# Group norm and two chained attention layers over 32 images

A Trainium2 kernel in raw Bass, and a series of changes to it. Each change is traced through the code, then its result is given.

The kernel runs 32 images through a group-normed attention layer with a residual and then a second attention layer, as two lanes of score tiles laid out in numbered slots. Each engine walks the slots in order: PE makes projections, scores, attention sums and transposes; ACT makes exponents, fp16 heads and copies; DVE makes row maxima, tails, reciprocals and additions; Pool makes lane 0's probability rows, `h32` and most splits; SP loads, transposes by DMA and stores. The `Steps` tables give the slot of every per-image step and, for `QK`, `QK_SPLIT` and `W`, the count its semaphore has after it. Weight setup stands between slots, counted on `setup_pe` and `setup_dve`, and a product runs once the operands it reads are counted. Most per-image buffers have two parities, while `bank_w` and `bank_t` are single PSUM banks handed from reader to next writer by counts such as `w_tailed` and `qk_out`.

## The inputs

The reference program's inputs, by name, type and shape:

~~~text
x: float32 [32, 128, 32, 32]
L0_conv_gn_w: float32 [128]
L0_conv_gn_b: float32 [128]
L0_conv_qkv_w: float32 [384, 128]
L0_conv_qkv_b: float32 [384]
L0_conv_proj_w: float32 [128, 128]
L0_conv_proj_b: float32 [128]
L1_conv_Wq: float32 [16, 128]
L1_conv_bq: float32 [16]
L1_conv_Wk: float32 [16, 128]
L1_conv_bk: float32 [16]
L1_conv_Wv: float32 [128, 128]
L1_conv_bv: float32 [128]
L1_conv_gamma: float32 [1]
~~~

## The kernel

This version passes the check below. Parts that the changes do not touch are left out, as marked.

~~~python
from contextlib import ExitStack
import math
import concourse.bass as bass
from concourse import mybir
F32 = mybir.dt.float32
F16 = mybir.dt.float16
ALU = mybir.AluOpType
ACT = mybir.ActivationFunctionType
AX = mybir.AxisListType
IMAGES = 32
C = 128
N = 1024
HALF = 512
TILES = N // C
PER_HALF = TILES // 2
CQK = C // 8
GROUP = C // 32
EPS = 1e-5
W_UP = 64.0
P_UP = 4096.0
BN = 6
RING = 4
VW = C + 2
GN_STEPS = 7
ROOT_STEPS = 4
K_SIDE, Q_SIDE = 1, 0
PARTS = (K_SIDE, K_SIDE, Q_SIDE, Q_SIDE)
TURNED = (slice(0, C), slice(C, 2 * C))
X_BUFS = 3
PAIRED = 2
SWING, ATTEND, ADD = (1, 0), 3, 4
FIRST_SLOT = -16
SETUP_QK, SETUP_V, SETUP_FOLD, SETUP_QK1, SET_UP = -8, -5, (0, 1), 2, 3
BIASED = -6
def start0(n):
    return n * TILES // 2 if n < PAIRED else (n - PAIRED // 2) * TILES
def start1(n):
    early = start0(PAIRED) + 1 + n * TILES
    return early if n < IMAGES - PAIRED else start1(IMAGES - PAIRED - 1) + TILES + (n - IMAGES + PAIRED) * TILES // 2
LAST_SLOT = start1(IMAGES - 1) + TILES // 2 + ADD
class Tile:
    def __init__(self, layer, n, t, lane, slot):
        self.layer, self.n, self.t, self.lane, self.slot = layer, n, t, lane, slot
        self.p = n % 2
def tiles_of_lane(lane):
    tiles = []
    for layer, start, paired in ((0, start0, range(PAIRED)), (1, start1, range(IMAGES - PAIRED, IMAGES))):
        for n in range(IMAGES):
            for t in range(TILES):
# ... lines 50 to 57 left out
LANES = [tiles_of_lane(lane) for lane in range(2)]
TILE_AT = [{tile.slot: tile for tile in tiles} for tiles in LANES]
class Steps:
    def __init__(self, *parts, first={}):
        steps = [(offset(n) if callable(offset) else start0(n) + offset, n, part)
                 for n in range(IMAGES) for part, offset in enumerate(first.get(n, parts))]
        steps.sort(key=lambda step: step[0])
        self.number = {step[1:]: i + 1 for i, step in enumerate(steps)}
        self.slots = {}
        for slot, n, part in steps:
            self.slots.setdefault(slot, []).append((Image(n), part))
    def at(self, slot):
        return self.slots.get(slot, [])
    def count(self, n, part):
        return self.number[n, part]
class Image:
    def __init__(self, n):
        self.n, self.p = n, n % 2
    def at_least(self, n):
        return self.n >= n
LOADS = Steps(-16)
LOADS_LEFT = -11
STATS = Steps(-12, -11, first={1: (-11, -11), 2: (-9, -9)})
GN = Steps(-10, -9, first={2: (-8, -7)})
ROOT, H_FULL = Steps(-8, first={1: (-9,), 2: (-6,)}), Steps(-7, first={1: (-8,), 2: (-5,)})
H_HEAD, H_TAIL = Steps(-7, first={2: (-5,)}), Steps(-6, first={1: (-7,), 2: (-4,)})
X_BIAS = Steps(-5, first={0: (2,), 1: (1,), 2: (0,), 3: (-4,)})
QK = Steps(-5, -4, -3, 0, first={0: (-5, -4, -3, -1), 1: (-4, -3, -2, -1), 2: (-4, -3, -2, 0)})
QK_SPLIT = Steps(-4, -3, -2, 1, first={0: (-5, -4, -3, -1), 1: (-3, -2, -1, 0), 2: (-3, -2, -1, 1)})
H_TAIL_FIRST = -6
V_SLOTS = {0: (1, 2), 1: (-1, 0)}
QK1_SLOTS = {0: (6, 7), 1: (8, 11), IMAGES - 1: (10, 11)}
V1_SLOTS = {0: (10, 11), 1: (9, 10), IMAGES - 1: (13, 14)}
V, QK1, V1 = (0, 1), (2, 3), (4, 5)
W = Steps(0, 1, 11, 15, 12, 14,
          first={n: V_SLOTS.get(n, (0, 1)) + QK1_SLOTS.get(n, (11, 15)) + V1_SLOTS.get(n, (12, 14))
                 for n in (0, 1, IMAGES - 1)})
QK1_COPY = Steps(12, 16, first={n: tuple(slot + 1 for slot in QK1_SLOTS[n]) for n in QK1_SLOTS})
X1_BIAS = Steps(15, first={0: (9,), IMAGES - 1: (12,)})
STORE = Steps(lambda n: start1(n) + 9, lambda n: start1(n) + 13,
              first={n: (lambda n: start1(n) + 6, lambda n: start1(n) + 8)
                     for n in range(IMAGES - PAIRED, IMAGES)})
def every_slot(body, first, end=LAST_SLOT + 1):
    for slot in range(first, end):
        body(slot)
def build(nc, x, gn_w, gn_b, qkv_w, qkv_b, proj_w, proj_b, Wq, bq, Wk, bk, Wv, bv, gamma, out):
    ctx = ExitStack()
    with ctx:
        def sb(name, shape, dt=F32):
            return ctx.enter_context(nc.sbuf_tensor(name, shape, dt))
        def ps(name, shape):
            return ctx.enter_context(nc.psum_tensor(name, shape, F32))
        def sem(name):
            return ctx.enter_context(nc.semaphore(name))
# ... lines 112 to 145 left out
        h32 = sb("h32", [C, N])
        h_head = sb("h_head", [C, 2, N], F16)
        h_tail = sb("h_tail", [C, 2, N], F16)
        qk32 = sb("qk32", [C, 2, 2, HALF])
        qk_head = sb("qk_head", [C, 2, 2, N], F16)
        qk_tail = sb("qk_tail", [C, 2, 2, N], F16)
        v_head = sb("v_head", [C, 2, TILES, VW], F16)
        v_tail = sb("v_tail", [C, 2, TILES, C], F16)
        x1 = sb("x1", [C, 2, N])
        x1b = sb("x1b", [C, 2, N])
        qk1 = sb("qk1", [C, 2, 3, HALF], F16)
        qk1_masked = sb("qk1_masked", [C, HALF], F16)
        v1_head = sb("v1_head", [C, 2, TILES, VW], F16)
        v1_tail = sb("v1_tail", [C, 2, TILES, C], F16)
        y = sb("y", [C, 2, HALF])
        prob = sb("prob", [C, 2, N])
        rows = [sb(f"rows{l}", [C, 2, 2, N], F16) for l in range(2)]
        nmax = [sb(f"nmax{l}", [C, TILES]) for l in range(2)]
        ebias = sb("ebias", [C, TILES])
        rinv = [sb(f"rinv{l}", [C, TILES]) for l in range(2)]
        normal = [sb(f"normal{l}", [C, C]) for l in range(2)]
        pt = [sb(f"pt{l}", [C, RING, 2 * TILES, C], F16) for l in range(2)]
        scores = [ps(f"scores{l}", [C, N]) for l in range(2)]
        mixed = [ps(f"mixed{l}", [C, HALF]) for l in range(2)]
        bank_t, bank_w = (ps(f"bank_{b}", [C, HALF]) for b in "tw")
        w_qkv_loaded = sem("w_qkv_loaded")
        w_loaded = sem("w_loaded")
# ... lines 173 to 217 left out
        def swings(tile):
            return 16 * (tile.i // RING + 1)
        def qk_bank(im, j):
            if im.n == 0 and j in (1, 2):
                return scores[1][:, (j - 1) * HALF:j * HALF]
            return bank_t[:, :] if im.n else bank_w[:, :]
        def two_before(tile):
            return LANES[tile.lane][tile.i - 2] if tile.i >= 2 else None
        @block.sync
        def _(sp):
            col = lambda v: v.rearrange("(p a) -> p a", a=1)
            def load_x(im):
                if im.at_least(X_BUFS):
                    sp.wait_ge(x_biased, im.n - X_BUFS + 1)
                    sp.wait_ge(h32_done, im.n - X_BUFS + 1)
                    sp.wait_ge(h_head_done, im.n - X_BUFS + 1)
                sp.dma_start(x_raw[:, im.n % X_BUFS, :], x_img[im.n]).then_inc(x_loaded[im.n % X_BUFS], 16)
            def store_y(im, h):
                sp.wait_ge(y_done, im.n * TILES + PER_HALF * (h + 1))
                sp.dma_start(out_img[im.n, :, h * HALF:(h + 1) * HALF], y[:, h, :]).then_inc(y_stored[h], 16)
            def swing(tile):
# ... lines 239 to 244 left out
                sp.dma_start_transpose(pt[l][:, i % RING, :, :],
                                       rows[l][:, i % 2, :, :].rearrange("p s n -> p (s n)")
                                       ).then_inc(swung[l][i % RING], 16)
            def body(slot):
                for im, _ in LOADS.at(slot):
                    load_x(im)
                if tile := TILE_AT[0].get(slot - SWING[0]):
                    swing(tile)
                for im, h in STORE.at(slot):
                    store_y(im, h)
                if tile := TILE_AT[1].get(slot - SWING[1]):
                    swing(tile)
# ... lines 257 to 268 left out
            for h in range(2):
                sp.wait_ge(y_stored[h], 16 * IMAGES)
        @block.gpsimd
        def _(pool):
# ... lines 273 to 283 left out
            nc.gpsimd.affine_select(out=gm, in_=gm, compare_op=ALU.is_ge, fill=0.0, base=GROUP - 1,
                                    pattern=[[GROUP, C // GROUP], [0, GROUP]],
                                    channel_multiplier=-1).then_inc(consts_made, 1)
            nc.gpsimd.memset(v_head[:, :, :, C:VW], 1.0).then_inc(consts_made, 1)
            nc.gpsimd.memset(v1_head[:, :, :, C:VW], 1.0).then_inc(consts_made, 1)
            def stand_apart():
                pool.sem_inc(waited, 1)
            def head_row0(tile):
                pool.wait_ge(exped[0], tile.i + 1)
                stand_apart()
                if early := two_before(tile):
                    pool.wait_ge(swung[0][early.i % RING], swings(early))
                    stand_apart()
                nc.gpsimd.tensor_scalar(rows[0][:, tile.i % 2, 0, :], prob[:, tile.i % 2, :], 1.0, 1.0, ALU.mult,
                                        ALU.mult).then_inc(row_headed[0], 1)
            def tail_row0(tile):
                pool.wait_ge(row_headed[0], tile.i + 1)
                nc.gpsimd.tensor_tensor(rows[0][:, tile.i % 2, 1, :], prob[:, tile.i % 2, :],
                                        rows[0][:, tile.i % 2, 0, :], ALU.subtract).then_inc(row_tailed[0], 1)
            def gn_root_out(im):
                s = im.n * ROOT_STEPS
# ... lines 305 to 317 left out
                pool.wait_ge(gn_root, s + 3)
                nc.gpsimd.tensor_tensor(gs[:, 5:6], gnb[:, 0:1], gs[:, 7:8], ALU.subtract).then_inc(gn_root, 1)
            def h_full(im):
                pool.wait_ge(gn_root, im.n * ROOT_STEPS + ROOT_STEPS)
                stand_apart()
                nc.gpsimd.tensor_scalar(h32[:, :], x_raw[:, im.n % X_BUFS, :], gs[:, 4:5], gs[:, 5:6], ALU.mult,
                                        ALU.add).then_inc(h32_done, 1)
            def h_tail_out(im):
                pool.wait_ge(h_head_done, im.n + 1)
                pool.wait_ge(h32_done, im.n + 1)
                nc.gpsimd.tensor_tensor(h_tail[:, im.p, :], h32[:, :], h_head[:, im.p, :],
                                        ALU.subtract).then_inc(h_tail_done, 1)
            def x_bias(im):
                if im.n == 0:
                    pool.wait_ge(setup_dve, DVE_BIAS)
                if im.at_least(2):
                    pool.wait_ge(x1_done, im.n * TILES - TILES)
                    stand_apart()
                nc.gpsimd.tensor_scalar(xb[:, im.p, :], x_raw[:, im.n % X_BUFS, :], bias0[:, 0:1], 1.0, ALU.add,
                                        ALU.mult).then_inc(x_biased, 1)
            def x1_bias(im):
                pool.wait_ge(x1_done, im.n * TILES + TILES)
                stand_apart()
                if im.at_least(2):
                    pool.wait_ge(y_done, im.n * TILES - TILES)
                    stand_apart()
                nc.gpsimd.tensor_scalar(x1b[:, im.p, :], x1[:, im.p, :], gam_bv[:, 0:1], 1.0,
                                        ALU.add, ALU.mult).then_inc(x1_biased, 1)
            def qk_split(im, j):
                s, h = PARTS[j], j % 2
                part = (slice(None), im.p, s, slice(h * HALF, (h + 1) * HALF))
                pool.wait_ge(qk_out, QK.count(im.n, j))
                stand_apart()
                if im.n == 1 and j == 0:
                    pool.wait_ge(qk_tailed, 4)
                    stand_apart()
                nc.gpsimd.tensor_scalar(qk_head[part], qk32[:, s, h, :], 1.0, 1.0, ALU.mult,
                                        ALU.mult).then_inc(qk_headed, 1)
                pool.wait_ge(qk_headed, QK_SPLIT.count(im.n, j))
                nc.gpsimd.tensor_tensor(qk_tail[part], qk32[:, s, h, :], qk_head[part],
                                        ALU.subtract).then_inc(qk_tailed, 1)
            def body(slot):
                for im, _ in ROOT.at(slot):
                    gn_root_out(im)
                for im, _ in H_FULL.at(slot):
                    h_full(im)
                for im, _ in H_TAIL.at(slot):
                    if im.n:
                        h_tail_out(im)
                for im, _ in X1_BIAS.at(slot):
                    x1_bias(im)
                for im, _ in X_BIAS.at(slot):
                    x_bias(im)
                for im, j in QK_SPLIT.at(slot):
                    if im.n:
                        qk_split(im, j)
                if tile := TILE_AT[0].get(slot):
                    head_row0(tile)
                    tail_row0(tile)
            every_slot(body, FIRST_SLOT)
        @block.scalar
        def _(act):
            col = lambda v: v.rearrange("(p a) -> p a", a=1)
            def exponent0(tile):
                act.wait_ge(ebiased, tile.i + 1)
                if tile.i >= 2:
                    act.wait_ge(row_tailed[0], tile.i - 1)
                nc.scalar.activation(prob[:, tile.i % 2, :], scores[0][:, :], ACT.Exp,
                                     bias=ebias[:, tile.i % TILES:tile.i % TILES + 1], scale=1.0).then_inc(exped[0], 1)
            def exponent1(tile):
                act.wait_ge(maxed[1], tile.i + 1)
                nc.scalar.activation(scores[1][:, :], scores[1][:, :], ACT.Exp,
                                     bias=nmax[1][:, tile.i % TILES:tile.i % TILES + 1],
                                     scale=1.0).then_inc(exped[1], 1)
            def head_row1(tile):
                if early := two_before(tile):
                    act.wait_ge(swung[1][early.i % RING], swings(early))
                act.wait_ge(exped[1], tile.i + 1)
                nc.scalar.activation(rows[1][:, tile.i % 2, 0, :], scores[1][:, :], ACT.Copy,
                                     scale=P_UP).then_inc(row_headed[1], 1)
            def norm(tile):
                l = tile.lane
                act.wait_ge(inverted[l], tile.i + 1)
                nc.scalar.activation(normal[l][:, :], mixed[l][:, 0:C], ACT.Copy,
                                     scale=rinv[l][:, tile.i % TILES:tile.i % TILES + 1]).then_inc(normed[l], 1)
            def qk_copy_out(im, j):
                s, h = PARTS[j], j % 2
                act.wait_ge(qk_made, QK.count(im.n, j))
                if im.at_least(1):
                    act.wait_ge(qk_tailed, QK_SPLIT.count(im.n - 1, j))
                bias, scale = (b_q, C ** -0.5 / W_UP) if s == Q_SIDE else (b_k, 1.0 / W_UP)
                nc.scalar.activation(qk32[:, s, h, :], qk_bank(im, j), ACT.Identity, bias=bias[:, 0:1],
                                     scale=scale).then_inc(qk_out, 1)
            def qk1_mask_out(im, h):
                act.wait_ge(w_made, W.count(im.n, QK1[h]))
                nc.scalar.activation(qk1_masked[:, :], bank_w[:, :], ACT.Identity, bias=b1_masked[:, h:h + 1],
                                     scale=masks[:, h:h + 1]).then_inc(qk1_headed, 1)
            def qk1_copy(im, h):
                act.wait_ge(w_tailed, W.count(im.n, QK1[h]))
                queries, copy = ((slice(64, 128), slice(0, 64)), (slice(0, 64), slice(64, 128)))[h]
                nc.scalar.activation(qk1[copy, im.p, 2, :], qk1[queries, im.p, h, :],
                                     ACT.Copy).then_inc(qk1_copied, 1)
            def h_head_out(im):
                act.wait_ge(gn_root, im.n * ROOT_STEPS + ROOT_STEPS)
                if im.at_least(2):
                    act.wait_ge(w_made, W.count(im.n - 2, V[1]))
                nc.scalar.activation(h_head[:, im.p, :], x_raw[:, im.n % X_BUFS, :], ACT.Identity, bias=gs[:, 5:6],
                                     scale=gs[:, 4:5]).then_inc(h_head_done, 1)
            def v_head_out(im, h):
                act.wait_ge(w_made, W.count(im.n, V[h]))
                nc.scalar.activation(v_head[:, im.p, PER_HALF * h:PER_HALF * (h + 1), 0:C],
                                     bank_w[:, :].rearrange("p (t c) -> p t c", c=C), ACT.Copy,
                                     scale=1.0 / W_UP).then_inc(v_headed, 1)
            def v1_head_out(im, h):
                act.wait_ge(w_made, W.count(im.n, V1[h]))
                nc.scalar.activation(v1_head[:, im.p, PER_HALF * h:PER_HALF * (h + 1), 0:C],
                                     bank_w[:, :].rearrange("p (t c) -> p t c", c=C),
                                     ACT.Copy).then_inc(v1_headed, 1)
            def body(slot):
                if tile := TILE_AT[1].get(slot):
                    exponent1(tile)
                    head_row1(tile)
                if tile := TILE_AT[0].get(slot):
                    exponent0(tile)
                for im, h in QK1_COPY.at(slot):
                    qk1_copy(im, h)
                for lane in range(2):
                    if tile := TILE_AT[lane].get(slot - ATTEND):
                        norm(tile)
                for im, part in W.at(slot):
                    if part in V:
                        v_head_out(im, part - V[0])
                    elif part in QK1:
                        qk1_mask_out(im, part - QK1[0])
                    else:
                        v1_head_out(im, part - V1[0])
                for im, j in QK.at(slot):
                    qk_copy_out(im, j)
                for im, _ in H_HEAD.at(slot):
                    h_head_out(im)
            act.dma_start(gnw[:, :], col(gn_w)).then_inc(gn_loaded, 16)
            act.dma_start(gnb[:, :], col(gn_b)).then_inc(gn_loaded, 16)
            for dst, src in ((b_q, col(qkv_b[0:C])), (b_k, col(qkv_b[C:2 * C])),
                             (b_v, col(qkv_b[2 * C:3 * C])), (b_proj, col(proj_b)), (b1_v, col(bv)),
                             (gam, col(gamma).partition_broadcast(C))):
                act.dma_start(dst[:, :], src).then_inc(b_loaded, 16)
            act.wait_ge(consts_made, 8)
            nc.scalar.activation(warm[:, :], minus_half[:, :], ACT.Exp)
            every_slot(body, FIRST_SLOT, BIASED)
            act.wait_ge(b_loaded, 16 * B_LOADS)
            act.wait_ge(setup_dve, DVE_B_Q)
            every_slot(body, BIASED, SET_UP)
            act.wait_ge(b1_loaded, 16 * B1_LOADS)
            act.wait_ge(setup_dve, DVE_ALL)
            every_slot(body, SET_UP)
        @block.vector
        def _(dve):
            def row_max(tile):
                l = tile.lane
                dve.wait_ge(scored[l], tile.i + 1)
                nc.vector.reduce_max(nmax[l][:, tile.i % TILES:tile.i % TILES + 1], scores[l][:, :], AX.X,
                                     negate=True).then_inc(maxed[l], 1)
            def exp_bias(tile):
                at = slice(tile.i % TILES, tile.i % TILES + 1)
                dve.wait_ge(maxed[0], tile.i + 1)
                nc.vector.tensor_scalar(ebias[:, at], nmax[0][:, at], math.log(P_UP), 1.0,
                                        ALU.add, ALU.mult).then_inc(ebiased, 1)
            def invert(tile):
                l = tile.lane
                dve.wait_ge(attended[l], tile.i + 1)
                nc.vector.reciprocal(rinv[l][:, tile.i % TILES:tile.i % TILES + 1],
                                     mixed[l][:, C:C + 1]).then_inc(inverted[l], 1)
            def tail_row1(tile):
                dve.wait_ge(row_headed[1], tile.i + 1)
                nc.vector.scalar_tensor_tensor(out=rows[1][:, tile.i % 2, 1, :], in0=scores[1][:, :], scalar=P_UP,
                                               in1=rows[1][:, tile.i % 2, 0, :], op0=ALU.mult,
                                               op1=ALU.subtract).then_inc(row_tailed[1], 1)
            def x1_out(tile):
                n, t, cols = tile.n, tile.t, slice(tile.t * C, (tile.t + 1) * C)
# ... lines 497 to 512 left out
            def gn_first(im, h):
                if h == 0:
                    dve.wait_ge(x_loaded[im.n % X_BUFS], 16 * (im.n // X_BUFS) + 16)
                nc.vector.bn_stats(stats[:, h, :], x_raw[:, im.n % X_BUFS, h * HALF:(h + 1) * HALF]).then_inc(gn_dve, 1)
                if h == 1:
                    dve.wait_ge(gn_dve, im.n * GN_STEPS + 2)
                    dve.sem_inc(waited_dve, 1)
                    nc.vector.bn_aggr(mv[:, :], stats[:, :, :]).then_inc(gn_dve, 1)
            def gn_second(im):
# ... lines 522 to 527 left out
                nc.vector.tensor_copy(gs[:, 0:1], mean).then_inc(gn_dve, 1)
                nc.vector.tensor_tensor(gs[:, 1:2], mv[:, 0:1], mean, ALU.subtract).then_inc(gn_dve, 1)
                dve.wait_ge(gn_dve, s + 5)
                nc.vector.tensor_scalar(gs[:, 2:3], gs[:, 1:2], gs[:, 1:2], mv[:, 1:2],
                                        ALU.mult, ALU.add).then_inc(gn_dve, 1)
            def gn_third(im):
                dve.wait_ge(gn_pe, im.n * 2 + 2)
                nc.vector.tensor_scalar(gs[:, 6:7], bank_t[:, 1:2], EPS, 1.0, ALU.add,
                                        ALU.mult).then_inc(gn_dve, 1)
            def qk1_tail_out(im, h):
                dve.wait_ge(qk1_headed, im.n * 2 + h + 1)
                nc.vector.scalar_tensor_tensor(out=qk1[:, im.p, h, :], in0=bank_w[:, :], scalar=b1_qk[:, h:h + 1],
                                               in1=qk1_masked[:, :], op0=ALU.add,
                                               op1=ALU.subtract).then_inc(w_tailed, 1)
            def v_tail_out(im, h):
                dve.wait_ge(v_headed, im.n * 2 + h + 1)
                ts = slice(PER_HALF * h, PER_HALF * (h + 1))
                nc.vector.scalar_tensor_tensor(out=v_tail[:, im.p, ts, :],
                                               in0=bank_w[:, :].rearrange("p (t c) -> p t c", c=C),
                                               scalar=1.0 / W_UP, in1=v_head[:, im.p, ts, 0:C], op0=ALU.mult,
                                               op1=ALU.subtract).then_inc(w_tailed, 1)
            def v1_tail_out(im, h):
                dve.wait_ge(v1_headed, im.n * 2 + h + 1)
                ts = slice(PER_HALF * h, PER_HALF * (h + 1))
                nc.vector.tensor_tensor(v1_tail[:, im.p, ts, :], bank_w[:, :].rearrange("p (t c) -> p t c", c=C),
                                        v1_head[:, im.p, ts, 0:C], ALU.subtract).then_inc(w_tailed, 1)
            def h_tail_first():
                dve.wait_ge(h_head_done, 1)
                dve.wait_ge(h32_done, 1)
                nc.vector.tensor_tensor(h_tail[:, 0, :], h32[:, :], h_head[:, 0, :],
                                        ALU.subtract).then_inc(h_tail_done, 1)
            def qk_split_first(j):
                s, h = PARTS[j], j % 2
                part = (slice(None), 0, s, slice(h * HALF, (h + 1) * HALF))
                dve.wait_ge(qk_out, j + 1)
                nc.vector.tensor_copy(qk_head[part], qk32[:, s, h, :]).then_inc(qk_headed, 1)
                dve.wait_ge(qk_headed, j + 1)
                nc.vector.tensor_tensor(qk_tail[part], qk32[:, s, h, :], qk_head[part],
                                        ALU.subtract).then_inc(qk_tailed, 1)
            def setup_qk():
                dve.wait_ge(setup_pe, 2)
                for i, j in enumerate((K_SIDE, Q_SIDE)):
                    turned_w = mixed[0][:, j * C:(j + 1) * C]
                    nc.vector.tensor_scalar(w_head[:, j, :], turned_w, W_UP, 1.0,
                                            ALU.mult, ALU.mult).then_inc(setup_dve, 1)
                    dve.wait_ge(setup_dve, 2 * i + 1)
                    nc.vector.scalar_tensor_tensor(out=w_tail[:, j, :], in0=turned_w, scalar=W_UP,
                                                   in1=w_head[:, j, :], op0=ALU.mult,
                                                   op1=ALU.subtract).then_inc(setup_dve, 1)
                dve.wait_ge(b_loaded, 16 * B_LOADS)
                nc.vector.tensor_scalar(b_q[:, :], b_q[:, :], C ** -0.5, 1.0, ALU.mult,
                                        ALU.mult).then_inc(setup_dve, 1)
            def setup_v():
                dve.wait_ge(setup_pe, 4)
                nc.vector.tensor_copy(w_vproj_t[:, :], mixed[1][:, 0:C]).then_inc(setup_dve, 1)
                nc.vector.tensor_scalar(w1_v_t[:, :], mixed[1][:, C:2 * C], gam[:, 0:1], 1.0, ALU.mult,
                                        ALU.mult).then_inc(setup_dve, 1)
            def setup_fold():
                dve.wait_ge(setup_pe, 7)
                nc.vector.tensor_scalar(w_head[:, 2, :], mixed[1][:, 2 * C:3 * C], W_UP, 1.0,
                                        ALU.mult, ALU.mult).then_inc(setup_dve, 1)
                dve.wait_ge(setup_dve, DVE_FOLD - 1)
                nc.vector.scalar_tensor_tensor(out=w_tail[:, 2, :], in0=mixed[1][:, 2 * C:3 * C],
                                               scalar=W_UP, in1=w_head[:, 2, :], op0=ALU.mult,
                                               op1=ALU.subtract).then_inc(setup_dve, 1)
                nc.vector.tensor_tensor(bias0[:, :], mixed[0][:, 3 * C:3 * C + 1], b_proj[:, :],
                                        ALU.add).then_inc(setup_dve, 1)
                nc.vector.tensor_tensor(gam_bv[:, :], gam[:, :], b1_v[:, :], ALU.mult).then_inc(setup_dve, 1)
            def setup_qk1():
                for h in range(2):
                    for r in range(8):
                        src = 2 * C + (CQK if (r < 4) == (h == 0) else 0)
                        done = nc.vector.tensor_copy(w1_qk_t[:, h, r * CQK:(r + 1) * CQK],
                                                     mixed[0][:, src:src + CQK])
                done.then_inc(setup_dve, 1)
                dve.wait_ge(consts_made, 8)
                low, high = ident[:, 0:64], ident[:, 64:128]
                odd = lambda v: v.rearrange("p (g e) -> p g e", e=32)[:, :, CQK:2 * CQK]
                for j, cells in enumerate((odd(low), high[:, 32:64], low[:, 32:64], odd(high))):
                    axes = AX.XY if j in (0, 3) else AX.X
                    nc.vector.tensor_reduce(mask_parts[:, j:j + 1], cells, axes, ALU.add).then_inc(setup_dve, 1)
                dve.wait_ge(setup_dve, DVE_QK1 + 4)
                for h in range(2):
                    nc.vector.tensor_tensor(masks[:, h:h + 1], mask_parts[:, 2 * h:2 * h + 1],
                                            mask_parts[:, 2 * h + 1:2 * h + 2], ALU.add).then_inc(setup_dve, 1)
                dve.wait_ge(setup_dve, DVE_QK1 + 6)
                dve.wait_ge(b1_loaded, 16 * B1_LOADS)
                for h in range(2):
                    nc.vector.tensor_tensor(b1_masked[:, h:h + 1], masks[:, h:h + 1], b1_qk[:, h:h + 1],
                                            ALU.mult).then_inc(setup_dve, 1)
            def body(slot):
                if tile := TILE_AT[1].get(slot):
                    row_max(tile)
                for im, part in W.at(slot - 1):
                    if part in V:
                        v_tail_out(im, part - V[0])
                    elif part in QK1:
                        qk1_tail_out(im, part - QK1[0])
                    else:
                        v1_tail_out(im, part - V1[0])
                if tile := TILE_AT[0].get(slot):
                    row_max(tile)
                    exp_bias(tile)
                added = [lane[slot - ADD] for lane in TILE_AT if slot - ADD in lane]
                for tile in added:
                    dve.wait_ge(turned[tile.lane], tile.i + 1)
                for tile in added:
                    (x1_out, y_out)[tile.layer](tile)
                if tile := TILE_AT[1].get(slot):
                    tail_row1(tile)
                for lane in TILE_AT:
                    if tile := lane.get(slot - ATTEND):
                        invert(tile)
                for im, h in STATS.at(slot):
                    gn_first(im, h)
                if slot == H_TAIL_FIRST:
                    h_tail_first()
                for im, step in GN.at(slot):
                    (gn_second, gn_third)[step](im)
                for im, j in QK_SPLIT.at(slot):
                    if im.n == 0:
                        qk_split_first(j)
            every_slot(body, FIRST_SLOT, SETUP_QK)
            setup_qk()
            every_slot(body, SETUP_QK, SETUP_V)
            setup_v()
            every_slot(body, SETUP_V, SETUP_FOLD[1])
            setup_fold()
            every_slot(body, SETUP_FOLD[1], SETUP_QK1)
            setup_qk1()
            every_slot(body, SETUP_QK1)
        @block.tensor
        def _(pe):
            mm = nc.tensor.matmul
            def split_product(dst, a_head, a_tail, b_head, b_tail, start=True, stop=True):
                mm(dst, a_head, b_head, start=start, stop=False)
                mm(dst, a_head, b_tail, start=False, stop=False)
                return mm(dst, a_tail, b_head, start=False, stop=stop)
            def scores_free(tile):
                if tile.i:
                    pe.wait_ge((exped[0], row_tailed[1])[tile.lane], tile.i)
            def score0(tile, h):
                p, t, into = tile.p, tile.t, scores[tile.lane]
                if h == 0:
                    scores_free(tile)
                    if t % PER_HALF < 2:
                        pe.wait_ge(qk_tailed, max(QK_SPLIT.count(tile.n, j) for j in range(3 if t < PER_HALF else 4)))
                ns, cols = slice(t * C, (t + 1) * C), slice(h * HALF, (h + 1) * HALF)
                done = split_product(into[:, cols],
                                     qk_head[:, p, Q_SIDE, ns], qk_tail[:, p, Q_SIDE, ns],
                                     qk_head[:, p, K_SIDE, cols], qk_tail[:, p, K_SIDE, cols])
                if h == 1:
                    done.then_inc(scored[tile.lane], 1)
            def score1(tile):
                n, p, t, into = tile.n, tile.p, tile.t, scores[tile.lane]
                scores_free(tile)
                if t < 2:
                    pe.wait_ge(qk1_copied, n * 2 + 2)
                half, ns = t // PER_HALF, slice((t % PER_HALF) * C, (t % PER_HALF + 1) * C)
                for h, low in enumerate((slice(0, 64), slice(64, 128))):
                    queries = half if h != half else 2
                    done = mm(into[:, h * HALF:(h + 1) * HALF], qk1[low, p, queries, ns],
                              qk1[low, p, h, :], start=True, stop=True)
                done.then_inc(scored[tile.lane], 1)
            def attend(tile):
                l, i, p = tile.lane, tile.i, tile.p
                r = i % RING
                vh, vt = ((v_head, v_tail), (v1_head, v1_tail))[tile.layer]
                pe.wait_ge(swung[l][r], swings(tile))
                if tile.t < 2:
                    pe.wait_ge(w_tailed, W.count(tile.n, (V, V1)[tile.layer][1]))
                if i:
                    pe.wait_ge(normed[l], i)
                for m in range(TILES):
                    head, tail = pt[l][:, r, m, :], pt[l][:, r, TILES + m, :]
                    mm(mixed[l][:, 0:C + 1], head, vh[:, p, m, 0:C + 1], start=(m == 0), stop=False)
                    mm(mixed[l][:, 0:C], head, vt[:, p, m, :], start=False, stop=False)
                    done = mm(mixed[l][:, 0:C + 1], tail, vh[:, p, m, 0:C + 1], start=False,
                              stop=(m == TILES - 1))
                done.then_inc(attended[l], 1)
            def adds_done(slot):
                for lane in TILE_AT:
                    if tile := lane.get(slot - ADD):
                        pe.wait_ge((x1_done, y_done)[tile.layer], tile.n * TILES + tile.t + 1)
            def evicted_here(slot):
                for im, j in QK.at(slot):
                    pe.wait_ge(qk_out, QK.count(im.n, j))
                for im, step in GN.at(slot):
                    pe.wait_ge(gn_dve, im.n * GN_STEPS + 6 + step)
            def back(tile):
                l = tile.lane
                pe.wait_ge(normed[l], tile.i + 1)
                nc.tensor.transpose(bank_t[:, TURNED[l]], normal[l][:, :], ident[:, :]).then_inc(turned[l], 1)
            def bank_t_read():
                if made["qk"]:
                    pe.wait_ge(qk_out, made["qk"])
                if made["gn"]:
                    pe.wait_ge(gn_dve, made["gn"])
            made = {"qk": 0, "gn": 0, "w": 0}
            def bank_w_read():
                if made["w"]:
                    pe.wait_ge(w_tailed, made["w"])
                made["w"] += 1
            def qk_project(im, j):
# ... lines 732 to 743 left out
            def v_project(im, h):
# ... lines 745 to 750 left out
                for j in range(PER_HALF):
                    ns = slice((PER_HALF * h + j) * C, (PER_HALF * h + j + 1) * C)
                    done = split_product(bank_w[:, j * C:(j + 1) * C], h_head[:, im.p, ns],
                                         h_tail[:, im.p, ns], w_head[:, 2, :], w_tail[:, 2, :])
                done.then_inc(w_made, 1)
            def qk1_project(im, h):
                pe.wait_ge(x1_done, im.n * TILES + PER_HALF * (h + 1))
                bank_w_read()
                mm(bank_w[:, :], w1_qk_t[:, h, :], x1[:, im.p, h * HALF:(h + 1) * HALF],
                   start=True, stop=True).then_inc(w_made, 1)
            def v1_project(im, h):
                pe.wait_ge(x1_done, im.n * TILES + PER_HALF * (h + 1))
                bank_w_read()
                for j in range(PER_HALF):
                    ns = slice((PER_HALF * h + j) * C, (PER_HALF * h + j + 1) * C)
                    done = mm(bank_w[:, j * C:(j + 1) * C], x1[:, im.p, ns], w1_v_t[:, :],
                              start=True, stop=True)
                done.then_inc(w_made, 1)
            def gn_product(im, step):
                bank_t_read()
                if step == 0:
                    if im.n == 0:
                        pe.wait_ge(consts_made, 6)
                    pe.wait_ge(gn_dve, im.n * GN_STEPS + 3)
                    src = mv[:, 0:1]
                else:
                    pe.wait_ge(gn_dve, im.n * GN_STEPS + 6)
                    src = gs[:, 2:3]
                made["gn"] = im.n * GN_STEPS + 6 + step
                mm(bank_t[:, step:step + 1], group_mean[:, :], src, start=True,
                   stop=True).then_inc(gn_pe, 1)
            def setup_turns():
                pe.wait_ge(w_qkv_loaded, 16 * 3)
                pe.wait_ge(consts_made, 8)
                for j in range(2):
                    nc.tensor.transpose(mixed[0][:, j * C:(j + 1) * C], w_qkv[:, j, :],
                                        ident[:, :]).then_inc(setup_pe, 1)
                pe.wait_ge(w_loaded, 16 * W_LOADS)
                nc.tensor.transpose(mixed[1][:, 0:C], w_proj[:, :], ident[:, :]).then_inc(setup_pe, 1)
                nc.tensor.transpose(mixed[1][:, C:2 * C], w1_v[:, :], ident[:, :]).then_inc(setup_pe, 1)
                pe.wait_ge(setup_dve, DVE_QK)
                nc.tensor.transpose(mixed[0][:, 2 * C:2 * C + 2 * CQK], w1_qk[:, :],
                                    ident[0:2 * CQK, 0:2 * CQK]).then_inc(setup_pe, 1)
            def setup_fold():
                pe.wait_ge(setup_dve, DVE_V)
                pe.wait_ge(b_loaded, 16 * B_LOADS)
                mm(mixed[1][:, 2 * C:3 * C], w_qkv[:, 2, :], w_vproj_t[:, :], start=True,
                   stop=True).then_inc(setup_pe, 1)
                mm(mixed[0][:, 3 * C:3 * C + 1], w_vproj_t[:, :], b_v[:, :], start=True,
                   stop=True).then_inc(setup_pe, 1)
            def body(slot):
                here = [lane.get(slot - ATTEND) for lane in TILE_AT]
                for tile in here:
                    if tile:
                        attend(tile)
                for im, part in W.at(slot):
                    if part in V:
                        v_project(im, part - V[0])
                    elif part in QK1:
                        qk1_project(im, part - QK1[0])
                    else:
                        v1_project(im, part - V1[0])
                adds_done(slot)
                for im, j in QK.at(slot):
                    qk_project(im, j)
                for im, step in GN.at(slot):
                    gn_product(im, step)
                first, second = (lane.get(slot + 1) for lane in TILE_AT)
                for tile in (second, first):
                    if tile and tile.layer == 1:
                        score1(tile)
                for tile in (second, first):
                    if tile and tile.layer == 0:
                        score0(tile, 0)
                        score0(tile, 1)
                if any(here):
                    evicted_here(slot)
                for tile in here:
                    if tile:
                        back(tile)
            every_slot(body, FIRST_SLOT, SETUP_QK)
            setup_turns()
            every_slot(body, SETUP_QK, SETUP_FOLD[0])
            setup_fold()
            every_slot(body, SETUP_FOLD[0], SET_UP)
            pe.wait_ge(setup_dve, DVE_ALL)
            every_slot(body, SET_UP)
_INS = ['x', 'L0_conv_gn_w', 'L0_conv_gn_b', 'L0_conv_qkv_w', 'L0_conv_qkv_b', 'L0_conv_proj_w',
        'L0_conv_proj_b', 'L1_conv_Wq', 'L1_conv_bq', 'L1_conv_Wk', 'L1_conv_bk', 'L1_conv_Wv',
        'L1_conv_bv', 'L1_conv_gamma']
def kernel(**inputs):
    import numpy as _np
    import concourse.bacc as _bacc
    from concourse import mybir as _mybir
    from concourse.bass_utils import run_bass_kernel_spmd as _run
    nc = _bacc.Bacc("TRN2", target_bir_lowering=False, num_devices=1)
    arrays, args = {}, []
    for name in _INS:
        a = _np.ascontiguousarray(inputs[name])
        arrays[f"in_{name}_dram"] = a
        args.append(nc.dram_tensor(f"in_{name}_dram", a.shape, _mybir.dt.from_np(a.dtype), kind="ExternalInput").ap())
    out = nc.dram_tensor("out_dram", inputs['x'].shape, _mybir.dt.float32, kind="ExternalOutput").ap()
# ... lines 853 to 856 left out
~~~

## The check

Each version is built for the chip and then run in the instruction-level simulator with its race detector on. The run must end, and the outputs must be finite and agree with the reference within bounds. A version can fail by a data race (a PSUM bank conflict among them), a semaphore race, a deadlock, NaN or inf, wrong values, a read of memory that it has not written, or a refusal by the build. The simulator fills memory that was never written with NaN and refuses most reads of bytes that still belong to an earlier tile.

## Change 1, to the kernel above

~~~diff
--- before.py
+++ after.py
@@ -82,15 +82,15 @@
 ROOT, H_FULL = Steps(-8, first={1: (-9,), 2: (-6,)}), Steps(-7, first={1: (-8,), 2: (-5,)})
 H_HEAD, H_TAIL = Steps(-7, first={2: (-5,)}), Steps(-6, first={1: (-7,), 2: (-4,)})
 X_BIAS = Steps(-5, first={0: (2,), 1: (1,), 2: (0,), 3: (-4,)})
-QK = Steps(-5, -4, -3, 0, first={0: (-5, -4, -3, -1), 1: (-4, -3, -2, -1), 2: (-4, -3, -2, 0)})
-QK_SPLIT = Steps(-4, -3, -2, 1, first={0: (-5, -4, -3, -1), 1: (-3, -2, -1, 0), 2: (-3, -2, -1, 1)})
+QK = Steps(-5, -4, -3, 0, first={0: (-5, -4, -3, 0), 1: (-4, -3, -2, -1), 2: (-4, -3, -2, 0)})
+QK_SPLIT = Steps(-4, -3, -2, 1, first={0: (-5, -4, -3, 0), 1: (-3, -2, -1, 0), 2: (-3, -2, -1, 1)})
 H_TAIL_FIRST = -6
-V_SLOTS = {0: (1, 2), 1: (-1, 0)}
+V_SLOTS = {1: (-1, 0)}
 QK1_SLOTS = {0: (6, 7), 1: (8, 11), IMAGES - 1: (10, 11)}
-V1_SLOTS = {0: (10, 11), 1: (9, 10), IMAGES - 1: (13, 14)}
+V1_SLOTS = {0: (8, 11), 1: (9, 10), IMAGES - 1: (13, 14)}
 V, QK1, V1 = (0, 1), (2, 3), (4, 5)
-W = Steps(0, 1, 11, 15, 12, 14,
-          first={n: V_SLOTS.get(n, (0, 1)) + QK1_SLOTS.get(n, (11, 15)) + V1_SLOTS.get(n, (12, 14))
+W = Steps(1, 2, 11, 15, 12, 14,
+          first={n: V_SLOTS.get(n, (1, 2)) + QK1_SLOTS.get(n, (11, 15)) + V1_SLOTS.get(n, (12, 14))
                  for n in (0, 1, IMAGES - 1)})
 QK1_COPY = Steps(12, 16, first={n: tuple(slot + 1 for slot in QK1_SLOTS[n]) for n in QK1_SLOTS})
 X1_BIAS = Steps(15, first={0: (9,), IMAGES - 1: (12,)})
~~~

The change moves image 0's last query projection and split to slot 0, the default `V` steps to slots 1 and 2, and the first of image 0's `V1` steps to slot 8. Two things are to be checked: whether each product in `bank_w` is fully read before the next one is written, and whether `w_tailed` reaches the count `attend` awaits without depending on later PE work.

`qk_bank` puts image 0's part 3 in `bank_w`. It is now made in slot 0 and read there by `qk_copy_out`, as `qk_out` 4. DVE's `qk_split_first(3)` awaits that 4 in `body(0)`, and `setup_fold()` follows `body(0)`. `v_project` multiplies by `w_head[:, 2, :]` and `w_tail[:, 2, :]`, written there, so its first product, still in slot 1, comes after the read. Later products await one `w_tailed` per earlier product in `bank_w_read`. Each tail waits for its head, so both readers have finished.

`W` fills slots 1, 2, 3, 4, 6, 7, 8, 9, 10, 11, one step each, and has at most one step in any later slot. A product of slot s is tailed in DVE's `body(s + 1)`, behind only the lane-1 `row_max`, whose scores PE issues in `body(s)`. Image 2's `V` steps are now in slots 9 and 10, counts 8 and 9. Its first `attend` awaits 9 in slot 11, and DVE's `body(11)` raises it using scores from PE's `body(10)`. Later images keep this spacing, start + 2 against start + 3, so no later PE work is needed.

Verdict: it passes the check.

Result: the version passed the check.

## Change 2, on top of change 1

~~~diff
--- before.py
+++ after.py
@@ -30,7 +30,7 @@
 PAIRED = 2
 SWING, ATTEND, ADD = (1, 0), 3, 4
 FIRST_SLOT = -16
-SETUP_QK, SETUP_V, SETUP_FOLD, SETUP_QK1, SET_UP = -8, -5, (0, 1), 2, 3
+SETUP_QK, SETUP_V, SETUP_FOLD, SETUP_QK1, SET_UP = -8, -5, -2, 1, 3
 BIASED = -6
 def start0(n):
     return n * TILES // 2 if n < PAIRED else (n - PAIRED // 2) * TILES
@@ -81,11 +81,11 @@
 GN = Steps(-10, -9, first={2: (-8, -7)})
 ROOT, H_FULL = Steps(-8, first={1: (-9,), 2: (-6,)}), Steps(-7, first={1: (-8,), 2: (-5,)})
 H_HEAD, H_TAIL = Steps(-7, first={2: (-5,)}), Steps(-6, first={1: (-7,), 2: (-4,)})
-X_BIAS = Steps(-5, first={0: (2,), 1: (1,), 2: (0,), 3: (-4,)})
-QK = Steps(-5, -4, -3, 0, first={0: (-5, -4, -3, 0), 1: (-4, -3, -2, -1), 2: (-4, -3, -2, 0)})
-QK_SPLIT = Steps(-4, -3, -2, 1, first={0: (-5, -4, -3, 0), 1: (-3, -2, -1, 0), 2: (-3, -2, -1, 1)})
+X_BIAS = Steps(-5, first={0: (0,), 1: (1,), 2: (0,), 3: (-4,)})
+QK = Steps(-5, -4, -3, 0, first={0: (-5, -4, -3, -2), 1: (-4, -3, -2, -1), 2: (-4, -3, -2, 0)})
+QK_SPLIT = Steps(-4, -3, -2, 1, first={0: (-5, -4, -3, -2), 1: (-3, -2, -1, 0), 2: (-3, -2, -1, 1)})
 H_TAIL_FIRST = -6
-V_SLOTS = {1: (-1, 0)}
+V_SLOTS = {0: (-1, 0), 1: (-1, 0)}
 QK1_SLOTS = {0: (6, 7), 1: (8, 11), IMAGES - 1: (10, 11)}
 V1_SLOTS = {0: (8, 11), 1: (9, 10), IMAGES - 1: (13, 14)}
 V, QK1, V1 = (0, 1), (2, 3), (4, 5)
@@ -434,16 +434,13 @@
                                      bank_w[:, :].rearrange("p (t c) -> p t c", c=C),
                                      ACT.Copy).then_inc(v1_headed, 1)
             def body(slot):
+                for im, h in QK1_COPY.at(slot):
+                    qk1_copy(im, h)
                 if tile := TILE_AT[1].get(slot):
                     exponent1(tile)
                     head_row1(tile)
                 if tile := TILE_AT[0].get(slot):
                     exponent0(tile)
-                for im, h in QK1_COPY.at(slot):
-                    qk1_copy(im, h)
-                for lane in range(2):
-                    if tile := TILE_AT[lane].get(slot - ATTEND):
-                        norm(tile)
                 for im, part in W.at(slot):
                     if part in V:
                         v_head_out(im, part - V[0])
@@ -455,6 +452,9 @@
                     qk_copy_out(im, j)
                 for im, _ in H_HEAD.at(slot):
                     h_head_out(im)
+                for lane in range(2):
+                    if tile := TILE_AT[lane].get(slot - ATTEND):
+                        norm(tile)
             act.dma_start(gnw[:, :], col(gn_w)).then_inc(gn_loaded, 16)
             act.dma_start(gnb[:, :], col(gn_b)).then_inc(gn_loaded, 16)
             for dst, src in ((b_q, col(qkv_b[0:C])), (b_k, col(qkv_b[C:2 * C])),
@@ -618,13 +618,6 @@
             def body(slot):
                 if tile := TILE_AT[1].get(slot):
                     row_max(tile)
-                for im, part in W.at(slot - 1):
-                    if part in V:
-                        v_tail_out(im, part - V[0])
-                    elif part in QK1:
-                        qk1_tail_out(im, part - QK1[0])
-                    else:
-                        v1_tail_out(im, part - V1[0])
                 if tile := TILE_AT[0].get(slot):
                     row_max(tile)
                     exp_bias(tile)
@@ -638,6 +631,13 @@
                 for lane in TILE_AT:
                     if tile := lane.get(slot - ATTEND):
                         invert(tile)
+                for im, part in W.at(slot):
+                    if part in V:
+                        v_tail_out(im, part - V[0])
+                    elif part in QK1:
+                        qk1_tail_out(im, part - QK1[0])
+                    else:
+                        v1_tail_out(im, part - V1[0])
                 for im, h in STATS.at(slot):
                     gn_first(im, h)
                 if slot == H_TAIL_FIRST:
@@ -651,9 +651,9 @@
             setup_qk()
             every_slot(body, SETUP_QK, SETUP_V)
             setup_v()
-            every_slot(body, SETUP_V, SETUP_FOLD[1])
+            every_slot(body, SETUP_V, SETUP_FOLD)
             setup_fold()
-            every_slot(body, SETUP_FOLD[1], SETUP_QK1)
+            every_slot(body, SETUP_FOLD, SETUP_QK1)
             setup_qk1()
             every_slot(body, SETUP_QK1)
         @block.tensor
@@ -816,23 +816,26 @@
                 for im, step in GN.at(slot):
                     gn_product(im, step)
                 first, second = (lane.get(slot + 1) for lane in TILE_AT)
-                for tile in (second, first):
-                    if tile and tile.layer == 1:
-                        score1(tile)
-                for tile in (second, first):
-                    if tile and tile.layer == 0:
-                        score0(tile, 0)
-                        score0(tile, 1)
-                if any(here):
-                    evicted_here(slot)
+                if first and first.layer == 0:
+                    score0(first, 0)
+                elif first:
+                    score1(first)
+                if second and second.layer == 1:
+                    score1(second)
+                elif second:
+                    score0(second, 0)
+                    score0(second, 1)
+                if first and first.layer == 0:
+                    score0(first, 1)
+                evicted_here(slot)
                 for tile in here:
                     if tile:
                         back(tile)
             every_slot(body, FIRST_SLOT, SETUP_QK)
             setup_turns()
-            every_slot(body, SETUP_QK, SETUP_FOLD[0])
+            every_slot(body, SETUP_QK, SETUP_FOLD)
             setup_fold()
-            every_slot(body, SETUP_FOLD[0], SET_UP)
+            every_slot(body, SETUP_FOLD, SET_UP)
             pe.wait_ge(setup_dve, DVE_ALL)
             every_slot(body, SET_UP)
 _INS = ['x', 'L0_conv_gn_w', 'L0_conv_gn_b', 'L0_conv_qkv_w', 'L0_conv_qkv_b', 'L0_conv_proj_w',
~~~

The change moves the setup folds and several image 0 steps earlier, runs the `W` tails in their own slot, and reorders scalar, vector and tensor work. Two things are to be checked: whether `w_head[:, 2, :]` and `w_tail[:, 2, :]` are ready before `v_project` first reads them, and whether the reordered bodies leave no cycle among `w_tailed`, `inverted`, `normed` and `scored`.

PE runs `setup_fold()` before `body(-2)`, awaiting only `DVE_V` and `b_loaded`, and raises `setup_pe` to 7. DVE's `setup_fold()` precedes its own `body(-2)` and needs that 7. Counts 8 and 9 on `setup_dve`, the writes of `w_head[:, 2, :]` and `w_tail[:, 2, :]`, thus need no PE work from slot -1, where `v_project` first reads them. Image 0's last query product lies in `bank_w` in slot -2, and `evicted_here(slot)`, now unconditional, awaits `qk_out` 4 before slot -1.

In slot s `attend` needs `normed` from ACT's slot s-1 or earlier and `w_tailed` from an earlier slot; image 2's second `V` step is in 10, its first `attend` in 11. `W` has at most one step per slot, so each product after the first awaits an earlier slot's tail. `row_max` needs `scored` from PE's slot s-1. `invert` needs `attend`, stands before the tails, and releases `norm` and then `back`. Scores for s+1 need `exped[0]` and `row_tailed[1]`, which rest on slot s's `row_max`. No wait points forward.

Verdict: it passes the check.

Result: the version passed the check.

## Change 3, on top of change 1

~~~diff
--- before.py
+++ after.py
@@ -81,11 +81,11 @@
 GN = Steps(-10, -9, first={2: (-8, -7)})
 ROOT, H_FULL = Steps(-8, first={1: (-9,), 2: (-6,)}), Steps(-7, first={1: (-8,), 2: (-5,)})
 H_HEAD, H_TAIL = Steps(-7, first={2: (-5,)}), Steps(-6, first={1: (-7,), 2: (-4,)})
-X_BIAS = Steps(-5, first={0: (2,), 1: (1,), 2: (0,), 3: (-4,)})
-QK = Steps(-5, -4, -3, 0, first={0: (-5, -4, -3, 0), 1: (-4, -3, -2, -1), 2: (-4, -3, -2, 0)})
-QK_SPLIT = Steps(-4, -3, -2, 1, first={0: (-5, -4, -3, 0), 1: (-3, -2, -1, 0), 2: (-3, -2, -1, 1)})
+X_BIAS = Steps(-5, first={0: (0,), 1: (1,), 2: (0,), 3: (-4,)})
+QK = Steps(-5, -4, -3, 0, first={0: (-5, -4, -3, -2), 1: (-4, -3, -2, -1), 2: (-4, -3, -2, 0)})
+QK_SPLIT = Steps(-4, -3, -2, 1, first={0: (-5, -4, -3, -2), 1: (-3, -2, -1, 0), 2: (-3, -2, -1, 1)})
 H_TAIL_FIRST = -6
-V_SLOTS = {1: (-1, 0)}
+V_SLOTS = {0: (-1, 0), 1: (-1, 0)}
 QK1_SLOTS = {0: (6, 7), 1: (8, 11), IMAGES - 1: (10, 11)}
 V1_SLOTS = {0: (8, 11), 1: (9, 10), IMAGES - 1: (13, 14)}
 V, QK1, V1 = (0, 1), (2, 3), (4, 5)
~~~

The change moves image 0's `X_BIAS` step to slot 0, its last query projection and split to slot -2, and its `V` steps to slots -1 and 0. Two things are to be checked: whether `x_bias` can see `setup_dve` reach `DVE_BIAS` without blocking work that DVE needs first, and whether both `setup_fold` functions are placed so that `v_project` has `w_head[:, 2, :]` and `w_tail[:, 2, :]`.

DVE adds `bias0` in `setup_fold()`, the tenth count on `setup_dve`: five in `setup_qk`, two in `setup_v`, then the fold's. It stands after DVE's `body(0)`, and `x_bias` holds Pool in slot 0 until then. DVE's `body(0)` uses PE's scores and ACT's row heads, and ACT's first exponents need no Pool row (`if tile.i >= 2`). This hold blocks nothing that DVE needs first.

`v_project` for image 0 now runs in PE's `body(-1)`. It multiplies by `w_head[:, 2, :]` and `w_tail[:, 2, :]`, counts 8 and 9 on `setup_dve`. PE's `setup_fold()` follows `every_slot(body, SETUP_QK, SETUP_FOLD[0])`, so it comes after `body(-1)`, and DVE's fold needs the `setup_pe` 7 it gives. PE stands before the product, waiting for count 9.

DVE is held as well. Its fold is behind `body(0)`, whose lane-1 `row_max` waits for `scored[1]` at 1, and PE issues those scores in `body(-1)` after the `W` step. Each engine waits for the other.

Verdict: it deadlocks.

Result: the version deadlocked.

~~~text
DeadlockException: Deadlock detected!
simulate(): machine quiescent with 51 timeline(s) still parked — deadlock:
  core 0 I-10189: parked on SemWait { wait: SyncWait { sync_type: semaphore, id: 137, ant_name: Some("scored1"), wait_mode: sem_ge_imm, wait_value: Some(1), wait_reg: None }, receive_overhead_ns: 7 }
  core 0 I-10191: parked on DeviceAcquire { device: Engine { engine: DVE, component: WAIT_STAGE }, role: OTHER, parts: DeviceParts { mask: 65535, mode: 0 } }
  core 0 I-10193: parked on DeviceAcquire { device: Engine { engine: DVE, component: WAIT_STAGE }, role: OTHER, parts: DeviceParts { mask: 65535, mode: 0 } }
  core 0 I-10195: parked on DeviceAcquire { device: Engine { engine: DVE, component: WAIT_STAGE }, role: OTHER, parts: DeviceParts { mask: 65535, mode: 0 } }
[cut]
~~~
